# A change to a kernel

A Trainium2 kernel in raw Bass. Each change is traced through the code before it is run; then its result is given, and at the end why.

## The inputs

From the reference program:

~~~python
kernel_name = 'mk_perceiver_d1_seqx_r8_d3f6a2'
~~~

The reference program's inputs, by name, type and shape:

~~~text
x: float32 [1, 128, 512]
ctx_4096: float32 [1, 2048, 512]
mask_BxSxS2_ff0: float32 [1, 128, 2048]
L0_xattn_wq: float32 [512, 4096]
L0_xattn_wk: float32 [512, 1024]
L0_xattn_wv: float32 [512, 1024]
L0_xattn_wo: float32 [4096, 512]
L0_attn_in_proj_w: float32 [18560, 512]
L0_attn_conv_w: float32 [10240, 1, 4]
L0_attn_conv_b: float32 [10240]
L0_attn_dt_bias: float32 [128]
L0_attn_A_log: float32 [128]
L0_attn_D: float32 [128]
L0_attn_norm_weight: float32 [8192]
L0_attn_out_proj_w: float32 [512, 8192]
L0_ffn_weight_quantized: int32 [131072]
L0_ffn_weight_scales: float32 [512, 32]
L0_ffn_weight_zero_points: int32 [512, 32]
L0_ffn_bias: float32 [512]
~~~

## The kernel

This version passes the check below. Parts that the changes do not touch are left out, as marked.

~~~python
from contextlib import ExitStack
import numpy as np
import concourse.bass as bass
from concourse import mybir
F32 = mybir.dt.float32
F32R = mybir.dt.float32r
I32 = mybir.dt.int32
ALU = mybir.AluOpType
ACT = mybir.ActivationFunctionType
X_AXIS = mybir.AxisListType.X
P = 128
DM = 512
KC = DM // P
SK = 2048
KB = SK // 512
KT = SK // P
G = 8
HG = 4
DH = 128
INTER = 8192
CH = INTER // 512
HC = 8
PH = 64
NS = 128
MH = 128
TAPS = 4
BCC = 4
XT_TILES = INTER // P + 4 * BCC
NG = 8
QG = 32
EPS = 1e-5
LOWEST = -3.4028234663852886e38
def at_least(eng, sem, count):
    if not isinstance(count, int) or count > 0:
        eng.wait_ge(sem, count)
def keep_wait_apart(eng):
    eng.nop(nofuse=True)
def build(nc, x, mask, ctx_t, rope_k_cos, rope_k_sin, rope_q_cos, rope_q_sin, wk, wv, wq, wo, w_dt, w_bc,
          w_hs, w_gate, w_out, conv_w, conv_b, dt_bias, a_log, d_skip, norm_w, q_packed, q_scale, q_zero,
          q_bias, out):
    with ExitStack() as whole:
        def sb(name, shape, dt=F32, scope=whole):
            return scope.enter_context(nc.sbuf_tensor(name, shape, dt))
        xres = sb("xres", [P, DM])
        xn = sb("xn", [P, DM])
        xnT = sb("xnT", [P, KC, P])
        ident = sb("ident", [P, P])
        ones = sb("ones", [P, P])
        upper = sb("upper", [P, P])
# ... lines 50 to 109 left out
        w_dt_sb = sb("w_dt_sb", [P, KC, MH], F32, mam)
# ... lines 111 to 114 left out
        dtb_bc = sb("dtb_bc", [P, MH], F32, mam)
# ... lines 116 to 126 left out
        bc_acc = sb("bc_acc", [P, 4 * BCC, P], F32, pre)
        bc_act = sb("bc_act", [P, 4 * BCC, P], F32, pre)
# ... lines 129 to 133 left out
        gm = sb("gm", [P, G, P], F32, mam)
        dt_x = sb("dt_x", [P, MH], F32, mam)
        dt_t = sb("dt_t", [P, 4, MH], F32, mam)
        dt = sb("dt", [P, MH], F32, mam)
        a_dt = sb("a_dt", [P, MH], F32, mam)
        x_dt = sb("x_dt", [P, 2, HC, PH], F32, mam)
        x_skip = sb("x_skip", [P, 2, 512], F32, mam)
        gate = sb("gate", [P, 2, 512], F32, mam)
# ... lines 142 to 144 left out
        pre = ExitStack()
        steps = sb("steps", [P, 2, HC, P], F32, pre)
        pre.close()
        m_t = sb("m_t", [P, 2, HC, P], F32, mam)
        y_gT_hi = sb("y_gT_hi", [P, 4, P], F32R, mam)
        y_gT_lo = sb("y_gT_lo", [P, 4, P], F32R, mam)
        square_sum = sb("square_sum", [P, 2], F32, mam)
        ms = sb("ms", [P, 1], F32, mam)
        ms_eps = sb("ms_eps", [P, 1], F32, mam)
        group_scale = sb("group_scale", [P, 1], F32, mam)
        mam.close()
        bank = [whole.enter_context(nc.psum_tensor(f"bank{i}", [P, 512], F32)) for i in range(8)]
        ring_a = bank[0:4]
        ring_b = bank[4:6]
        pv_bank, oq_bank = bank[6], bank[7]
        names = """consts_ready x_in mask_in tables_in bias_in wk_in wv_in wq_in wo_in out_stored
            norm_stats norm_agg norm_eps norm_rstd xn_ready xnT_mm xnT_ready
            ctx_hi_ready ctx_lo_ready wk_hi_ready wk_lo_ready wv_hi_ready wv_lo_ready
            kproj_ready krope_mul krope_add k_hi_ready k_lo_ready
            qproj_ready qrope_mul qrope_add qT_mm qT_hi_ready qT_lo_ready
            vproj_ready v_copied vT_mm v_hi_ready v_lo_ready
            scores_ready scores_masked neg_max_ready probs_ready pT_mm pt_hi_ready pt_lo_ready pv_ready
            inv_sum_ready diag_ready bcast_mm bcast_ready attn_out_ready oproj_ready res_added
            small_in dequant_in dt_in gate_in0 gate_in1 hs_in0 hs_in1 wout_in0 wout_in1
            dt_mm dt_step dt_act neg_a a_dt_ready bc_mm bc_tap bc_conv bc_act_ready steps_even steps_odd segsum_mm decay_ready
            g_mm gm_ready digits_ready digits_off weights_ready wT_mm wT_ready
            hs_mm hs_tap hs_conv hs_act hsT_mm x_ready m_ready gate_mm gate_act y_mm y_sum y_gated square_ready
            xnT_hi_ready xnT_lo_ready gate_hi_ready gate_lo_ready wout_hi_ready wout_lo_ready
            ygT_mm ygT_hi_ready ygT_lo_ready out_mm ms_sum ms_eps_ready scale_ready out_added
            ffn_mm ffn_bias""".split()
        s = {n: whole.enter_context(nc.semaphore(n)) for n in names}
        ctx_in = [whole.enter_context(nc.semaphore(f"ctx_in{b}")) for b in range(KB)]
        rope_k_in = [whole.enter_context(nc.semaphore(f"rope_k_in{b}")) for b in range(KB)]
        gate_in, hs_in, wout_in = ([s[f"{n}{i}"] for i in range(2)] for n in ("gate_in", "hs_in", "wout_in"))
        tap_chain = whole.enter_context(nc.semaphore("tap_chain"))
# ... lines 180 to 182 left out
        def _(sp):
# ... lines 184 to 209 left out
            for i in range(BCC):
                ring, sem = (w_gate_sb, gate_in) if i < 2 else (w_out_sb, wout_in)
                sp.dma_start(ring[:, i % 2, :, :], w_bc[i]).then_inc(sem[i % 2], 16)
            sp.wait_ge(s["res_added"], G)
            sp.dma_start(w_dt_sb[:, :, :], w_dt).then_inc(s["dt_in"], 16)
            for dst, src in ((dtb_bc, dt_bias), (alog_bc, a_log), (d_bc, d_skip)):
                sp.dma_start(dst[:, :], src.partition_broadcast(P)).then_inc(s["small_in"], 16)
            sp.dma_start(cw[:, :, :], conv_w).then_inc(s["small_in"], 16)
            sp.dma_start(cb[:, :], conv_b).then_inc(s["small_in"], 16)
# ... lines 219 to 224 left out
            for i in range(2):
                sp.wait_ge(s["bc_mm"], i + 1)
                sp.dma_start(w_gate_sb[:, i, :, :], w_gate[i]).then_inc(gate_in[i], 16)
            for i in range(2):
                sp.wait_ge(s["bc_mm"], i + 3)
                sp.dma_start(w_out_sb[:, i, :, :], w_out[i]).then_inc(wout_in[i], 16)
            def refill(n, i, hs, gate, out_w):
# ... lines 232 to 255 left out
        def _(pe):
            def pairs(dst, left_hi, left_lo, right_hi, right_lo, first, last):
                pe.matmul(dst, left_hi, right_hi, start=first, stop=False)
                pe.matmul(dst, left_hi, right_lo, start=False, stop=False)
                return pe.matmul(dst, left_lo, right_hi, start=False, stop=last)
            def transpose_norm(n):
                pe.wait_ge(s["xn_ready"], n)
                for c in range(KC):
                    last = pe.transpose(oq_bank[:, c * P:(c + 1) * P], xn[:, c * P:(c + 1) * P], ident[:, :])
                last.then_inc(s["xnT_mm"], 1)
            def first_head(g):
                return isinstance(g, int) and g == 0
# ... lines 268 to 279 left out
            def project_q(g):
                pe.wait_ge(s["wq_in"], 16 * (g + 1))
                if first_head(g):
                    pe.wait_ge(s["xnT_ready"], 1)
                for c in range(KC):
                    last = pe.matmul(oq_bank[:, :], xnT[:, c, :], wq_sb[:, c, :], start=c == 0, stop=c == KC - 1)
                last.then_inc(s["qproj_ready"], 1)
            def transpose_q(g):
                pe.wait_ge(s["qrope_add"], g + 1)
                if not first_head(g):
                    pe.wait_ge(s["v_lo_ready"], KB * g - 1)
                for h in range(HG):
                    last = pe.transpose(ring_b[0][:, h * P:(h + 1) * P], rope_a[:, 0, h * P:(h + 1) * P], ident[:, :])
                last.then_inc(s["qT_mm"], 1)
            def project_qk_and_half_v(g):
                project_q(g)
                project_k_block(g, 0)
                transpose_q(g)
                for b in range(1, KB):
                    project_k_block(g, b)
                project_v_block(g, 0)
                project_v_block(g, 1)
            def project_v_block(g, b):
                if b == 0:
                    pe.wait_ge(s["wv_lo_ready"], g + 1)
                pe.wait_ge(s["krope_mul"], KB * g + b + 1)
                for c in range(KC):
                    last = pairs(ring_a[b][:, :], wv_hi[:, c, :], wv_lo[:, c, :],
                                 ctx_hi[:, c, b * 512:(b + 1) * 512], ctx_lo[:, c, b * 512:(b + 1) * 512],
                                 c == 0, c == KC - 1)
                last.then_inc(s["vproj_ready"], 1)
# ... lines 311 to 325 left out
            def scores(g):
                pe.wait_ge(s["qT_lo_ready"], g + 1)
                for h in range(HG):
                    for b in range(KB):
# ... lines 330 to 335 left out
                        pairs(ring_a[b][:, :], qT_hi[:, h, :], qT_lo[:, h, :], k_hi[:, b * 512:(b + 1) * 512],
                              k_lo[:, b * 512:(b + 1) * 512], True, True).then_inc(s["scores_ready"], 1)
                    if h == 0:
                        transpose_v_block(g, KB - 1)
# ... lines 340 to 366 left out
            def project_out(g):
                pe.wait_ge(s["wo_in"], 16 * (g + 1))
                pe.wait_ge(s["attn_out_ready"], g + 1)
                for h in range(HG):
                    last = pe.matmul(oq_bank[:, :], probs[:, 1, h * P:(h + 1) * P], wo_sb[:, h, :],
                                     start=h == 0, stop=h == HG - 1)
                last.then_inc(s["oproj_ready"], 1)
# ... lines 374 to 387 left out
            transpose_v_block(0, 2)
            with pe.Fori(0, G - 1) as g:
                scores(g)
                project_qk_and_half_v(g + 1)
                attend(g, False)
                transpose_v_block(g + 1, 0)
                project_v_block(g + 1, 3)
                transpose_v_block(g + 1, 1)
                project_out(g)
                transpose_v_block(g + 1, 2)
            scores(G - 1)
            attend(G - 1, True)
            project_out(G - 1)
            transpose_norm(2)
            pe.wait_ge(s["xnT_ready"], 2)
            pe.wait_ge(s["dt_in"], 16)
            for c in range(KC):
                last = pe.matmul(bank[0][:, 0:MH], xnT[:, c, :], w_dt_sb[:, c, :], start=c == 0, stop=c == KC - 1)
            last.then_inc(s["dt_mm"], 1)
            def project_transposed(dst, w, done):
                for t in range(4):
                    for c in range(KC):
                        last = pe.matmul(dst[:, t * P:(t + 1) * P], w[:, c, t * P:(t + 1) * P], xnT[:, c, :],
                                         start=c == 0, stop=c == KC - 1)
                last.then_inc(done, 1)
            for i in range(BCC):
                ring, sem = (w_gate_sb, gate_in) if i < 2 else (w_out_sb, wout_in)
                pe.wait_ge(sem[i % 2], 16)
                project_transposed(bank[1 + i], ring[:, i % 2, :, :], s["bc_mm"])
            def segment_sums(n):
                for i in range(2):
                    pe.wait_ge(s["steps_odd" if i else "steps_even"], n + 1)
                    if i == 1:
                        pe.wait_ge(s["dt_step"], 1)
                    at_least(pe, s["decay_ready"], 2 * n + i - 1)
                    for j in range(2):
                        dst = bank[(5 + 2 * i + j) % 8]
                        last = pe.matmul(dst[:, :], below[:, :],
                                         steps[:, i, 4 * j:4 * j + 4, :].rearrange("p h l -> p (h l)"),
                                         start=True, stop=True)
                    last.then_inc(s["segsum_mm"], 1)
            segment_sums(0)
            with pe.Fori(1, CH // 2) as n:
                segment_sums(n)
            pe.wait_ge(s["bc_act_ready"], BCC)
            pe.wait_ge(s["decay_ready"], CH)
            for g in range(G):
                last = pe.matmul(bank[5 + g // 4][:, (g % 4) * P:(g % 4 + 1) * P], bc_act[:, g, :], bc_act[:, 8 + g, :],
                                 start=True, stop=True)
            last.then_inc(s["g_mm"], 1)
            def hs_step(n, i):
                pe.wait_ge(hs_in[i], 16 * n + 16)
                if not (isinstance(n, int) and n == 0):
                    pe.wait_ge(s["hs_conv"], 12 * (2 * n + i - 1))
                project_transposed(bank[i], w_hs_sb[:, i, :, :], s["hs_mm"])
            def out_step(n, i):
                pe.wait_ge(s["wout_lo_ready"], 2 * n + i + 1)
                pe.wait_ge(s["ygT_lo_ready"], 4 * (2 * n + i + 1))
                if i == 0:
                    at_least(pe, s["out_added"], n)
                for t in range(4):
                    last = pairs(bank[6][:, :], y_gT_hi[:, t, :], y_gT_lo[:, t, :], w_out_hi[:, i, t, :],
                                 w_out_lo[:, i, t, :], i == 0 and t == 0, i == 1 and t == 3)
                last.then_inc(s["out_mm"], 1)
            def chunk_step(n, i, first, last_chunk):
                c = 2 * n + i
                if not last_chunk:
                    hs_step(n + i, 1 - i)
                pe.wait_ge(s["hs_act"], c + 1)
                at_least(pe, s["x_ready"], c)
                for t in range(4):
                    last = pe.transpose(bank[3][:, t * P:(t + 1) * P], hsT[:, i, t, :], ident[:, :])
                last.then_inc(s["hsT_mm"], 1)
                pe.wait_ge(s["gate_lo_ready"], c + 1)
                at_least(pe, s["gate_act"], c)
                for k in range(KC):
                    last = pairs(bank[2][:, :], xnT_hi[:, k, :], xnT_lo[:, k, :], w_gate_hi[:, k, :],
                                 w_gate_lo[:, i, k, :], k == 0, k == KC - 1)
                last.then_inc(s["gate_mm"], 1)
                pe.wait_ge(s["x_ready"], c + 1)
                pe.wait_ge(s["m_ready"], c + 1)
                at_least(pe, s["y_sum"], c)
                for h in range(HC):
                    last = pe.matmul(bank[4][:, h * PH:(h + 1) * PH], m_t[:, i, h, :], x_dt[:, i, h, :],
                                     start=True, stop=True)
                last.then_inc(s["y_mm"], 1)
                if not first:
                    out_step(n + i - 1, 1 - i)
                pe.wait_ge(s["y_gated"], c + 1)
                if not (isinstance(n, int) and n == 0 and i == 0):
                    pe.wait_ge(s["ygT_lo_ready"], 4 * c)
                for t in range(4):
                    last = pe.transpose(bank[5][:, t * P:(t + 1) * P], y[:, i, t * P:(t + 1) * P], ident[:, :])
                last.then_inc(s["ygT_mm"], 1)
            hs_step(0, 0)
            pe.wait_ge(s["gm_ready"], 2)
            chunk_step(0, 0, True, False)
            chunk_step(0, 1, False, False)
            with pe.Fori(1, CH // 2 - 1) as n:
                chunk_step(n, 0, False, False)
                chunk_step(n, 1, False, False)
            chunk_step(CH // 2 - 1, 0, False, False)
            chunk_step(CH // 2 - 1, 1, False, True)
            out_step(CH // 2 - 1, 1)
            pe.wait_ge(s["weights_ready"], 1)
            for c in range(KC):
                for o in range(KC):
                    last = pe.transpose(bank[c][:, o * P:(o + 1) * P], weights[:, o, c * P:(c + 1) * P],
# ... lines 496 to 500 left out
            for c in range(KC):
                last = pe.matmul(bank[4][:, :], xnT[:, c, :], wT[:, c, :], start=c == 0, stop=c == KC - 1)
            last.then_inc(s["ffn_mm"], 1)
        @block.scalar
        def _(act):
            act.wait_ge(s["xnT_mm"], 1)
            act.activation(xnT[:, :, :].rearrange("p c t -> p (c t)"), oq_bank[:, :], ACT.Copy).then_inc(s["xnT_ready"], 1)
            def q_high(g):
                act.wait_ge(s["qT_mm"], g + 1)
                act.activation(qT_hi[:, :, :].rearrange("p h t -> p (h t)"), ring_b[0][:, :], ACT.Copy)\
                    .then_inc(s["qT_hi_ready"], 1)
            def k_high(g, b):
                act.wait_ge(s["krope_add"], KB * g + b + 1)
                act.activation(k_hi[:, b * 512:(b + 1) * 512], rope_a[:, (b + 1) % 2, :], ACT.Copy)\
                    .then_inc(s["k_hi_ready"], 1)
            def q_and_k_high(g):
                k_high(g, 0)
                q_high(g)
                for b in range(1, KB):
                    k_high(g, b)
            def v_copy(g, b):
                act.wait_ge(s["vproj_ready"], KB * g + max(b, 2 * (b % 2)) + 1)
                act.wait_ge(s["krope_add"], KB * g + KB)
                if b >= 2:
                    act.wait_ge(s["vT_mm"], KB * g + b - 1)
                act.activation(rope_b[:, b % 2, :], ring_a[b][:, :], ACT.Copy).then_inc(s["v_copied"], 1)
            def v_high(g, b):
                act.wait_ge(s["vT_mm"], KB * g + b + 1)
                act.activation(v_hi[:, 4 * b:4 * b + 4, :].rearrange("p t d -> p (t d)"), ring_b[b % 2][:, :],
                               ACT.Copy).then_inc(s["v_hi_ready"], 1)
            def v_rest(g):
                for b in range(KB - 1):
                    v_high(g, b)
                    if b + 2 < KB:
                        v_copy(g, b + 2)
            def exps(g):
                for h in range(HG):
                    act.wait_ge(s["neg_max_ready"], HG * g + h + 1)
                    act.activation(probs[:, h, :], probs[:, h, :], ACT.Exp, bias=neg_max[:, h:h + 1],
                                   accum_out=row_sum[:, h:h + 1]).then_inc(s["probs_ready"], 1)
            def pt_high(g, last_head):
                for t in range(KT):
                    if t == 2:
                        act.wait_ge(s["k_lo_ready"], KB * (g + (1 if last_head else 2)))
                    act.wait_ge(s["pT_mm"], KT * g + t + 1)
                    act.activation(pt_hi[t % 3], ring_b[(t + 1) % 2][:, :], ACT.Copy).then_inc(s["pt_hi_ready"], 1)
                if not last_head:
                    v_copy(g + 1, 1)
                act.wait_ge(s["bcast_mm"], g + 1)
                act.activation(probs[:, 2, 0:512], ring_b[1][:, :], ACT.Copy).then_inc(s["bcast_ready"], 1)
            def ctx_high(b):
                act.wait_ge(ctx_in[b], 16)
                act.activation(ctx_hi[:, :, b * 512:(b + 1) * 512], ctx_raw[:, b, :, :], ACT.Copy)\
                    .then_inc(s["ctx_hi_ready"], 1)
# ... lines 555 to 565 left out
            v_rest(0)
            with act.Fori(0, G - 1) as g:
                v_high(g, KB - 1)
                exps(g)
# ... lines 570 to 574 left out
            exps(G - 1)
            pt_high(G - 1, True)
            act.wait_ge(s["xnT_mm"], 2)
            act.activation(xnT[:, :, :].rearrange("p c t -> p (c t)"), oq_bank[:, :], ACT.Copy).then_inc(s["xnT_ready"], 1)
            act.wait_ge(s["xnT_ready"], 2)
            act.activation(xnT_hi[:, :, :], xnT[:, :, :], ACT.Copy).then_inc(s["xnT_hi_ready"], 1)
            act.wait_ge(s["small_in"], 96)
            act.activation(alog_bc[:, :], alog_bc[:, :], ACT.Exp).then_inc(s["neg_a"], 1)
            act.wait_ge(s["dt_step"], 2)
            act.activation(dt_t[:, 1, :], dt_t[:, 0, :], ACT.Exp).then_inc(s["dt_act"], 1)
            act.wait_ge(s["dt_act"], 1)
            act.activation(dt_t[:, 2, :], dt_t[:, 1, :], ACT.Ln, bias=1.0).then_inc(s["dt_act"], 1)
            for i in range(BCC):
                act.wait_ge(s["bc_mm"], i + 1)
                for t in range(4):
                    tile = 4 * i + t
                    act.activation(bc_acc[:, tile, :], bank[1 + i][:, t * P:(t + 1) * P], ACT.Identity,
                                   bias=cb[:, INTER // P + tile:INTER // P + tile + 1],
                                   scale=cw[:, INTER // P + tile, 3:4]).then_inc(s["bc_tap"], 1)
            with act.Fori(0, CH // 2) as n:
                for i in range(2):
                    act.wait_ge(s["segsum_mm"], 2 * n + i + 1)
                    for j in range(2):
                        src = bank[(5 + 2 * i + j) % 8]
                        last = act.activation(
                            decay[:, bass.ds(16 * n + 8 * i + 4 * j, 4), :].rearrange("p h l -> p (h l)"),
                            src[:, :], ACT.Exp)
                    last.then_inc(s["decay_ready"], 1)
            for i in range(BCC):
                act.wait_ge(s["bc_conv"], 4 * (i + 1))
                act.activation(bc_act[:, 4 * i:4 * i + 4, :].rearrange("p t l -> p (t l)"),
                               bc_acc[:, 4 * i:4 * i + 4, :].rearrange("p t l -> p (t l)"), ACT.Silu)\
                    .then_inc(s["bc_act_ready"], 1)
            def gate_high(n, i):
                act.wait_ge(gate_in[i], 16 * n + 32)
                act.activation(w_gate_hi[:, :, :], w_gate_sb[:, i, :, :], ACT.Copy).then_inc(s["gate_hi_ready"], 1)
            def out_high(n, i):
                act.wait_ge(wout_in[i], 16 * n + 32)
                if isinstance(n, int) and n == 0:
                    if i == 0:
                        act.wait_ge(s["g_mm"], 1)
                else:
                    act.wait_ge(s["out_mm"], 2 * n + i - 1)
                act.activation(w_out_hi[:, i, :, :], w_out_sb[:, i, :, :], ACT.Copy).then_inc(s["wout_hi_ready"], 1)
            def tap_step(n, i):
                c = 2 * n + i
                act.wait_ge(s["hs_mm"], c + 1)
                if not (isinstance(n, int) and n == 0):
                    act.wait_ge(s["hs_act"], c - 1)
                for t in range(4):
                    act.activation(conv[:, i, t, :], bank[i][:, t * P:(t + 1) * P], ACT.Identity,
                                   bias=cb[:, bass.ds(4 * c + t, 1)],
                                   scale=cw[:, bass.ds(4 * c + t, 1), 3:4].rearrange("p a b -> p (a b)"))\
                        .then_inc(s["hs_tap"], 1)
            def silu_step(n, i):
                c = 2 * n + i
                act.wait_ge(s["hs_conv"], 12 * (c + 1))
                if not (isinstance(n, int) and n == 0):
                    act.wait_ge(s["hsT_mm"], c - 1)
                act.activation(hsT[:, i, :, :].rearrange("p t l -> p (t l)"),
                               conv[:, i, :, :].rearrange("p t l -> p (t l)"), ACT.Silu).then_inc(s["hs_act"], 1)
            def chunk_act(n, i, last_chunk):
                c = 2 * n + i
                if not last_chunk:
                    tap_step(n + i, 1 - i)
                act.wait_ge(s["gate_mm"], c + 1)
                if not (isinstance(n, int) and n == 0):
                    act.wait_ge(s["y_gated"], c - 1)
                act.activation(gate[:, i, :], bank[2][:, :], ACT.Silu).then_inc(s["gate_act"], 1)
                if not last_chunk:
                    gate_high(n + i, 1 - i)
                    silu_step(n + i, 1 - i)
                out_high(n, i)
                act.wait_ge(s["y_gated"], c + 1)
                if i == 0:
                    at_least(act, s["ms_sum"], n)
                if not (isinstance(n, int) and n == 0 and i == 0):
                    act.wait_ge(s["square_ready"], c)
                act.activation(bank[7][:, :], y[:, i, :], ACT.Square, accum_out=square_sum[:, i:i + 1])\
                    .then_inc(s["square_ready"], 1)
                act.wait_ge(s["ygT_mm"], c + 1)
                at_least(act, s["out_mm"], c)
                for t in range(4):
                    act.activation(y_gT_hi[:, t, :], bank[5][:, t * P:(t + 1) * P], ACT.Identity,
                                   scale=nw[:, bass.ds(4 * c + t, 1)]).then_inc(s["ygT_hi_ready"], 1)
            act.wait_ge(s["bc_act_ready"], BCC)
            gate_high(0, 0)
            tap_step(0, 0)
            silu_step(0, 0)
            chunk_act(0, 0, False)
            chunk_act(0, 1, False)
            with act.Fori(1, CH // 2 - 1) as n:
                chunk_act(n, 0, False)
                chunk_act(n, 1, False)
            chunk_act(CH // 2 - 1, 0, False)
            chunk_act(CH // 2 - 1, 1, True)
            for c in range(KC):
                act.wait_ge(s["wT_mm"], c + 1)
                act.activation(wT[:, c, :], bank[c][:, :], ACT.Copy).then_inc(s["wT_ready"], 1)
            act.wait_ge(s["xnT_mm"], 3)
            act.activation(xnT[:, :, :].rearrange("p c t -> p (c t)"), oq_bank[:, :], ACT.Copy).then_inc(s["xnT_ready"], 1)
        @block.vector
        def _(dve):
            def layer_norm(n):
                dve.bn_stats(stats[:, :], xres[:, :]).then_inc(s["norm_stats"], 1)
                dve.wait_ge(s["norm_stats"], n)
                dve.bn_aggr(mean_var[:, :], stats[:, :]).then_inc(s["norm_agg"], 1)
                dve.wait_ge(s["norm_rstd"], n)
                dve.tensor_scalar(xn[:, :], xres[:, :], mean_var[:, 0:1], rstd[:, 0:1], ALU.subtract, ALU.mult)\
                    .then_inc(s["xn_ready"], 1)
            def k_rotate(g, b):
# ... lines 686 to 689 left out
                if b >= 2:
                    dve.wait_ge(s["k_lo_ready"], KB * g + b - 1)
                dve.tensor_tensor(rope_a[:, slot, :], ring_a[b][:, :], cos_k[:, blk], ALU.mult)
                dve.tensor_tensor(rope_b[0:64, slot, :], ring_a[b][64:128, :], sin_k[64:128, blk], ALU.mult)
                dve.tensor_tensor(rope_b[64:128, slot, :], ring_a[b][0:64, :], sin_k[0:64, blk], ALU.mult)\
                    .then_inc(s["krope_mul"], 1)
# ... lines 696 to 698 left out
            def q_rotate(g):
# ... lines 700 to 709 left out
                dve.scalar_tensor_tensor(qb[:, :, 0, :], q[:, :, 1, :], -1.0, sin, ALU.mult, ALU.mult)
                dve.tensor_tensor(qb[:, :, 1, :], q[:, :, 0, :], sin, ALU.mult).then_inc(s["qrope_mul"], 1)
                dve.wait_ge(s["qrope_mul"], g + 1)
                dve.tensor_tensor(rope_a[:, 0, :], rope_a[:, 0, :], rope_b[:, 0, :], ALU.add).then_inc(s["qrope_add"], 1)
            def q_low(g):
                dve.wait_ge(s["qT_hi_ready"], g + 1)
                dve.tensor_tensor(qT_lo[:, :, :].rearrange("p h t -> p (h t)"), ring_b[0][:, :],
                                  qT_hi[:, :, :].rearrange("p h t -> p (h t)").bitcast(F32), ALU.subtract)\
                    .then_inc(s["qT_lo_ready"], 1)
            def q_and_k(g):
                q_rotate(g)
                k_rotate(g, 0)
                k_rotate(g, 1)
                q_low(g)
                k_rotate(g, 2)
                k_rotate(g, 3)
            def v_low(g, b):
                dve.wait_ge(s["v_hi_ready"], KB * g + b + 1)
                dve.tensor_tensor(v_lo[:, 4 * b:4 * b + 4, :].rearrange("p t d -> p (t d)"), ring_b[b % 2][:, :],
                                  v_hi[:, 4 * b:4 * b + 4, :].rearrange("p t d -> p (t d)").bitcast(F32),
                                  ALU.subtract).then_inc(s["v_lo_ready"], 1)
# ... lines 731 to 745 left out
            def pt_low(g):
                for t in range(KT):
                    dve.wait_ge(s["pt_hi_ready"], KT * g + t + 1)
                    dve.tensor_tensor(pt_lo[t % 3], ring_b[(t + 1) % 2][:, :], pt_hi[t % 3].bitcast(F32), ALU.subtract)\
                        .then_inc(s["pt_lo_ready"], 1)
            def normalise(g):
                dve.wait_ge(s["probs_ready"], HG * (g + 1))
                dve.reciprocal(inv_sum[:, :], row_sum[:, :]).then_inc(s["inv_sum_ready"], 1)
                dve.wait_ge(s["inv_sum_ready"], g + 1)
                dve.wait_ge(s["pT_mm"], KT * (g + 1))
                dve.tensor_tensor(probs[:, 0, 0:512].rearrange("p (h t) -> p h t", h=HG),
                                  ident[:, :].unsqueeze(1).broadcast_to([P, HG, P]),
                                  inv_sum[:, :].unsqueeze(2).broadcast_to([P, HG, P]), ALU.mult)\
                    .then_inc(s["diag_ready"], 1)
            def scale_out(g):
                dve.wait_ge(s["bcast_ready"], g + 1)
                dve.wait_ge(s["pv_ready"], g + 1)
                dve.tensor_tensor(probs[:, 1, 0:512], pv_bank[:, :], probs[:, 2, 0:512], ALU.mult)\
                    .then_inc(s["attn_out_ready"], 1)
            def add_out(g):
                dve.wait_ge(s["oproj_ready"], g + 1)
                dve.tensor_tensor(xres[:, :], xres[:, :], oq_bank[:, :], ALU.add).then_inc(s["res_added"], 1)
                dve.wait_ge(s["res_added"], g + 1)
            dve.wait_ge(s["x_in"], 16)
            layer_norm(1)
            def ctx_low(b):
                dve.wait_ge(s["ctx_hi_ready"], b + 1)
                dve.tensor_tensor(ctx_lo[:, :, b * 512:(b + 1) * 512], ctx_raw[:, b, :, :],
                                  ctx_hi[:, :, b * 512:(b + 1) * 512].bitcast(F32), ALU.subtract)\
                    .then_inc(s["ctx_lo_ready"], 1)
            def first_k_rotate(b):
                dve.wait_ge(rope_k_in[b], 32)
                k_rotate(0, b)
# ... lines 779 to 789 left out
            for b in range(KB - 1):
                v_low(0, b)
            with dve.Fori(0, G - 1) as g:
                mask_scores(g)
                q_and_k(g + 1)
# ... lines 795 to 797 left out
                v_low(g + 1, 0)
                v_low(g + 1, 1)
                add_out(g)
                v_low(g + 1, 2)
            mask_scores(G - 1)
            pt_low(G - 1)
            normalise(G - 1)
            scale_out(G - 1)
            add_out(G - 1)
            layer_norm(2)
            dve.wait_ge(s["small_in"], 96)
            dve.wait_ge(s["dt_mm"], 1)
            dve.tensor_tensor(dt_x[:, :], bank[0][:, 0:MH], dtb_bc[:, :], ALU.add).then_inc(s["dt_step"], 1)
            dve.wait_ge(s["dt_step"], 1)
            dve.scalar_tensor_tensor(dt_t[:, 0, :], dt_x[:, :], -1.0, dt_x[:, :], ALU.mult, ALU.min)\
                .then_inc(s["dt_step"], 1)
            dve.wait_ge(s["xnT_hi_ready"], 1)
            dve.tensor_tensor(xnT_lo[:, :, :], xnT[:, :, :], xnT_hi[:, :, :].bitcast(F32), ALU.subtract)\
                .then_inc(s["xnT_lo_ready"], 1)
            dve.wait_ge(s["dt_act"], 1)
            dve.tensor_scalar(dt[:, :], dt_t[:, 1, :], 1.0, -1.0, ALU.add, ALU.add).then_inc(s["dt_step"], 1)
            dve.wait_ge(s["dt_step"], 3)
            dve.tensor_scalar(dt_t[:, 3, :], dt[:, :], 0.0, None, ALU.is_equal).then_inc(s["dt_step"], 1)
            dve.wait_ge(s["dt_step"], 4)
            dve.tensor_tensor(dt[:, :], dt[:, :], dt_t[:, 3, :], ALU.add).then_inc(s["dt_step"], 1)
            dve.wait_ge(s["dt_step"], 5)
            dve.reciprocal(dt[:, :], dt[:, :]).then_inc(s["dt_step"], 1)
            dve.wait_ge(s["dt_step"], 6)
            dve.wait_ge(s["dt_act"], 2)
            dve.tensor_tensor(dt_t[:, 2, :], dt_t[:, 2, :], dt[:, :], ALU.mult).then_inc(s["dt_step"], 1)
            dve.wait_ge(s["dt_step"], 7)
            dve.tensor_tensor(dt_t[:, 2, :], dt_t[:, 2, :], dt_t[:, 3, :], ALU.add).then_inc(s["dt_step"], 1)
            dve.wait_ge(s["dt_step"], 8)
            dve.tensor_tensor(dt_t[:, 2, :], dt_t[:, 2, :], dt_t[:, 1, :], ALU.mult).then_inc(s["dt_step"], 1)
            dve.wait_ge(s["dt_step"], 9)
            dve.scalar_tensor_tensor(dt[:, :], dt_x[:, :], 0.0, dt_t[:, 2, :], ALU.max, ALU.add)\
                .then_inc(s["dt_step"], 1)
            dve.wait_ge(s["dt_step"], 10)
            dve.wait_ge(s["neg_a"], 1)
            dve.scalar_tensor_tensor(a_dt[:, :], dt[:, :], -1.0, alog_bc[:, :], ALU.mult, ALU.mult)\
                .then_inc(s["a_dt_ready"], 1)
            dve.wait_ge(s["a_dt_ready"], 1)
            def steps_chunk(n):
                if not (isinstance(n, int) and n == 0):
                    dve.wait_ge(s["segsum_mm"], 2 * n - 1)
                dve.tensor_tensor(steps[:, 0, :, :], upper[:, :].unsqueeze(1).broadcast_to([P, HC, P]),
                                  a_dt[:, bass.ds(2 * HC * n, HC)].unsqueeze(2).broadcast_to([P, HC, P]), ALU.mult)\
                    .then_inc(s["steps_even"], 1)
            def bc_taps(i, steps_of):
                dve.wait_ge(s["bc_tap"], 4 * (i + 1))
                for k in range(1, TAPS):
                    if k > 1:
                        dve.wait_ge(tap_chain, 4 * (2 * i + k - 1))
                    for t in range(4):
                        tile = 4 * i + t
                        dve.scalar_tensor_tensor(
                            bc_acc[:, tile, k:], bank[1 + i][:, t * P:t * P + P - k],
                            cw[:, INTER // P + tile, TAPS - 1 - k:TAPS - k], bc_acc[:, tile, k:], ALU.mult, ALU.add)\
                            .then_inc(tap_chain if k < TAPS - 1 else s["bc_conv"], 1)
                    if k - 1 < len(steps_of):
                        steps_chunk(steps_of[k - 1])
            steps_chunk(0)
            bc_taps(0, [1, 2])
            bc_taps(1, [3, 4])
            bc_taps(2, [5, 6])
            bc_taps(3, [7])
            dve.wait_ge(s["g_mm"], 1)
            for j in range(2):
                dve.tensor_tensor(gm[:, 4 * j:4 * j + 4, :],
                                  bank[5 + j][:, :].rearrange("p (g l) -> p g l", g=4),
                                  upper[:, :].unsqueeze(1).broadcast_to([P, 4, P]), ALU.mult).then_inc(s["gm_ready"], 1)
            def digits_of_weights():
                dve.wait_ge(s["dequant_in"], 48)
                dve.wait_ge(s["m_ready"], CH)
                dve.tensor_scalar(digits[:, :, :, 0], packed[:, :, :], 15, None, ALU.bitwise_and)\
                    .then_inc(s["digits_ready"], 1)
                dve.tensor_scalar(digits[:, :, :, 1], packed[:, :, :], 4, None, ALU.arith_shift_right)\
                    .then_inc(s["digits_ready"], 1)
            def subtract_zeros():
                dve.wait_ge(s["digits_ready"], 2)
                for o in range(KC):
                    dve.tensor_tensor(weights[:, o, :].rearrange("p (g k) -> p g k", g=QG),
                                      digits[:, o, :, :].rearrange("p (g k) two -> p g (k two)", g=QG),
                                      zero_sb[:, o, :].unsqueeze(2).broadcast_to([P, QG, DM // QG]), ALU.subtract)\
                        .then_inc(s["digits_off"], 1)
            def scale_weights():
                dve.wait_ge(s["digits_off"], KC)
                for o in range(KC):
                    last = dve.tensor_tensor(weights[:, o, :].rearrange("p (g k) -> p g k", g=QG),
                                             weights[:, o, :].rearrange("p (g k) -> p g k", g=QG),
                                             scale_sb[:, o, :].unsqueeze(2).broadcast_to([P, QG, DM // QG]), ALU.mult)
                last.then_inc(s["weights_ready"], 1)
            def gate_low(n, i):
                dve.wait_ge(s["gate_hi_ready"], 2 * n + i + 1)
                dve.tensor_tensor(w_gate_lo[:, i, :, :], w_gate_sb[:, i, :, :], w_gate_hi[:, :, :].bitcast(F32),
                                  ALU.subtract).then_inc(s["gate_lo_ready"], 1)
            def ygT_low(n, i):
                c = 2 * n + i
                dve.wait_ge(s["ygT_hi_ready"], 4 * (c + 1))
                for t in range(4):
                    dve.scalar_tensor_tensor(y_gT_lo[:, t, :], bank[5][:, t * P:(t + 1) * P],
                                             nw[:, bass.ds(4 * c + t, 1)], y_gT_hi[:, t, :].bitcast(F32),
                                             ALU.mult, ALU.subtract).then_inc(s["ygT_lo_ready"], 1)
            def conv_step(n, i):
                c = 2 * n + i
                dve.wait_ge(s["hs_tap"], 4 * (c + 1))
                for k in range(1, TAPS):
                    if k > 1:
                        dve.wait_ge(s["hs_conv"], 12 * c + 4 * (k - 1))
                    for t in range(4):
                        w = cw[:, bass.ds(4 * c + t, 1), TAPS - 1 - k:TAPS - k].rearrange("p a b -> p (a b)")
                        dve.scalar_tensor_tensor(conv[:, i, t, k:], bank[i][:, t * P:t * P + P - k], w,
                                                 conv[:, i, t, k:], ALU.mult, ALU.add).then_inc(s["hs_conv"], 1)
            def add_group(n):
                dve.wait_ge(s["out_mm"], 2 * (n + 1))
                dve.wait_ge(s["scale_ready"], n + 1)
                dve.scalar_tensor_tensor(xres[:, :], bank[6][:, :], group_scale[:, 0:1], xres[:, :], ALU.mult, ALU.add)\
                    .then_inc(s["out_added"], 1)
                dve.wait_ge(s["out_added"], n + 1)
            def chunk_dve(n, i, first_group, last_chunk):
                c = 2 * n + i
                dve.wait_ge(s["hsT_mm"], c + 1)
                if not first_group:
                    dve.wait_ge(s["y_mm"], c - 1)
                hs = bank[3][:, :].rearrange("p (h d) -> p h d", h=HC)
                dve.tensor_tensor(x_dt[:, i, :, :], hs, dt[:, bass.ds(HC * c, HC)].unsqueeze(2)
                                  .broadcast_to([P, HC, PH]), ALU.mult)
                dve.tensor_tensor(x_skip[:, i, :].rearrange("p (h d) -> p h d", h=HC), hs,
                                  d_bc[:, bass.ds(HC * c, HC)].unsqueeze(2).broadcast_to([P, HC, PH]), ALU.mult)\
                    .then_inc(s["x_ready"], 1)
                if last_chunk:
                    digits_of_weights()
                else:
                    conv_step(n + i, 1 - i)
                dve.wait_ge(s["y_mm"], c + 1)
                dve.wait_ge(s["x_ready"], c + 1)
                if not first_group:
                    dve.wait_ge(s["ygT_mm"], c - 1)
                    dve.wait_ge(s["square_ready"], c - 1)
                dve.tensor_tensor(y[:, i, :], bank[4][:, :], x_skip[:, i, :], ALU.add).then_inc(s["y_sum"], 1)
                dve.wait_ge(s["y_sum"], c + 1)
                dve.wait_ge(s["gate_act"], c + 1)
                dve.tensor_tensor(y[:, i, :], y[:, i, :], gate[:, i, :], ALU.mult).then_inc(s["y_gated"], 1)
                if last_chunk:
                    subtract_zeros()
                else:
                    gate_low(n + i, 1 - i)
                ygT_low(n, i)
                if i == 0 and not first_group:
                    add_group(n - 1)
            gate_low(0, 0)
            conv_step(0, 0)
            chunk_dve(0, 0, True, False)
            chunk_dve(0, 1, True, False)
            with dve.Fori(1, CH // 2 - 1) as n:
                chunk_dve(n, 0, False, False)
                chunk_dve(n, 1, False, False)
            chunk_dve(CH // 2 - 1, 0, False, False)
            chunk_dve(CH // 2 - 1, 1, False, True)
            scale_weights()
            add_group(CH // 2 - 1)
            layer_norm(3)
            dve.wait_ge(s["xn_ready"], 3)
            dve.wait_ge(s["bias_in"], 16)
            dve.tensor_tensor(xres[:, :], xres[:, :], bias_bc[:, :], ALU.add).then_inc(s["ffn_bias"], 1)
            dve.wait_ge(s["ffn_bias"], 1)
            dve.wait_ge(s["ffn_mm"], 1)
            dve.tensor_tensor(xres[:, :], xres[:, :], bank[4][:, :], ALU.add).then_inc(s["ffn_bias"], 1)
        @block.gpsimd
        def _(pool):
            def norm_scale(n):
                pool.wait_ge(s["norm_agg"], n)
                pool.tensor_scalar(var_eps[:, :], mean_var[:, 1:2], EPS, None, ALU.add).then_inc(s["norm_eps"], 1)
                pool.wait_ge(s["norm_eps"], n)
                pool.tensor_tensor(rstd[:, :], var_eps[:, :], half_neg[:, :], ALU.pow).then_inc(s["norm_rstd"], 1)
            def split_weight(raw, hi, lo, arrived, hi_done, lo_done, g):
                pool.wait_ge(arrived, 16 * (g + 1))
                keep_wait_apart(pool)
                pool.tensor_copy(hi[:, :, :], raw[:, :, :]).then_inc(hi_done, 1)
                pool.wait_ge(hi_done, g + 1)
                pool.tensor_tensor(lo[:, :, :], raw[:, :, :], hi[:, :, :].bitcast(F32), ALU.subtract)\
                    .then_inc(lo_done, 1)
            def k_low(g):
                for b in range(KB):
                    blk = slice(b * 512, (b + 1) * 512)
                    pool.wait_ge(s["k_hi_ready"], KB * g + b + 1)
                    pool.tensor_tensor(k_lo[:, blk], rope_a[:, (b + 1) % 2, :], k_hi[:, blk].bitcast(F32), ALU.subtract)\
                        .then_inc(s["k_lo_ready"], 1)
            def split_weights(g):
                split_weight(wk_raw, wk_hi, wk_lo, s["wk_in"], s["wk_hi_ready"], s["wk_lo_ready"], g)
                split_weight(wv_raw, wv_hi, wv_lo, s["wv_in"], s["wv_hi_ready"], s["wv_lo_ready"], g)
# ... lines 989 to 991 left out
            pool.affine_select(out=ident[:, :], in_=ones[:, :], compare_op=ALU.is_equal, fill=0.0, base=0,
                               pattern=[[-1, P]], channel_multiplier=1).then_inc(s["consts_ready"], 1)
            pool.affine_select(out=upper[:, :], in_=ones[:, :], compare_op=ALU.is_ge, fill=0.0, base=0,
                               pattern=[[1, P]], channel_multiplier=-1).then_inc(s["consts_ready"], 1)
            pool.affine_select(out=below[:, :], in_=ones[:, :], compare_op=ALU.is_gt, fill=0.0, base=0,
                               pattern=[[-1, P]], channel_multiplier=1).then_inc(s["consts_ready"], 1)
            norm_scale(1)
            split_weights(0)
            k_low(0)
            with pool.Fori(1, G) as g:
                split_weights(g)
                k_low(g)
            norm_scale(2)
            pool.wait_ge(s["a_dt_ready"], 1)
            for n in range(CH // 2):
                if n > 0:
                    pool.wait_ge(s["segsum_mm"], 2 * n)
                pool.tensor_tensor(steps[:, 1, :, :], upper[:, :].unsqueeze(1).broadcast_to([P, HC, P]),
                                   a_dt[:, (2 * n + 1) * HC:(2 * n + 2) * HC].unsqueeze(2).broadcast_to([P, HC, P]),
                                   ALU.mult).then_inc(s["steps_odd"], 1)
            def out_low(n, i):
                pool.wait_ge(s["wout_hi_ready"], 2 * n + i + 1)
                pool.tensor_tensor(w_out_lo[:, i, :, :], w_out_sb[:, i, :, :], w_out_hi[:, i, :, :].bitcast(F32),
                                   ALU.subtract).then_inc(s["wout_lo_ready"], 1)
            def decay_products(n, i):
                c = 2 * n + i
                if isinstance(n, int) and n == 0:
                    pool.wait_ge(s["gm_ready"], 2)
                    pool.wait_ge(s["decay_ready"], CH)
                else:
                    pool.wait_ge(s["y_mm"], c - 1)
                pool.tensor_tensor(m_t[:, i, :, :], decay[:, bass.ds(HC * c, HC), :], gm[:, :, :], ALU.mult)\
                    .then_inc(s["m_ready"], 1)
            def group_norm(n):
                pool.wait_ge(s["square_ready"], 2 * (n + 1))
                pool.tensor_tensor(ms[:, :], square_sum[:, 0:1], square_sum[:, 1:2], ALU.add).then_inc(s["ms_sum"], 1)
                pool.wait_ge(s["ms_sum"], n + 1)
                keep_wait_apart(pool)
                pool.tensor_scalar(ms_eps[:, :], ms[:, :], NG / INTER, EPS, ALU.mult, ALU.add)\
                    .then_inc(s["ms_eps_ready"], 1)
                pool.wait_ge(s["ms_eps_ready"], n + 1)
# ... lines 1033 to 1035 left out
            decay_products(0, 1)
            with pool.Fori(1, CH // 2) as n:
                decay_products(n, 0)
                out_low(n - 1, 0)
# ... lines 1040 to 1046 left out
_F = np.float32
def _rope_tables():
    freq = _F(1.0) / _F(10000.0) ** (np.arange(0, DH, 2, dtype=_F) / _F(DH))
    angle = np.arange(SK, dtype=_F)[:, None] * freq[None, :].astype(_F)
    cos, sin = np.cos(angle.astype(np.float64)), np.sin(angle.astype(np.float64))
    k_cos = np.concatenate([cos.T, cos.T]).astype(_F)
    k_sin = np.concatenate([sin.T, -sin.T]).astype(_F)
    q_scale = 1.0 / np.sqrt(float(DH))
    return k_cos, k_sin, (cos[:P] * q_scale).astype(_F), (sin[:P] * q_scale).astype(_F)
def kernel(**inputs):
# ... lines 1057 to 1059 left out
    def by_input(w, columns):
        return w.reshape(KC, P, -1, columns).transpose(2, 1, 0, 3)
# ... lines 1062 to 1091 left out
    for name, v in laid.items():
        arrays[f"in_{name}"] = v = np.ascontiguousarray(v)
        args.append(nc.dram_tensor(f"in_{name}", v.shape, mybir.dt.from_np(v.dtype), kind="ExternalInput").ap())
    args.append(nc.dram_tensor("out_x", (P, DM), F32, kind="ExternalOutput").ap())
# ... lines 1096 to 1099 left out
~~~

## The check

Each version is built for the chip and then run in the instruction-level simulator with its race detector on. The run must end, and the outputs must be finite and agree with the reference within bounds. A version can fail by a data race, a semaphore race, a deadlock, NaN or inf, wrong values, a read of memory that it has not written, or a refusal by the build. The simulator fills memory that was never written with NaN and refuses most reads of bytes that still belong to an earlier tile.

## Change 1, to the kernel above

~~~diff
--- before.py
+++ after.py
@@ -157,6 +157,9 @@
         ring_a = bank[0:4]
         ring_b = bank[4:6]
         pv_bank, oq_bank = bank[6], bank[7]
+        dt_bank = bank[1]
+        bc_bank = [bank[0], bank[2], bank[3], bank[4]]
+        segsum_bank = [bank[5], bank[6], bank[7], bank[1]]
         names = """consts_ready x_in mask_in tables_in bias_in wk_in wv_in wq_in wo_in out_stored
             norm_stats norm_agg norm_eps norm_rstd xn_ready xnT_mm xnT_ready
             ctx_hi_ready ctx_lo_ready wk_hi_ready wk_lo_ready wv_hi_ready wv_lo_ready
@@ -402,7 +405,7 @@
             pe.wait_ge(s["xnT_ready"], 2)
             pe.wait_ge(s["dt_in"], 16)
             for c in range(KC):
-                last = pe.matmul(bank[0][:, 0:MH], xnT[:, c, :], w_dt_sb[:, c, :], start=c == 0, stop=c == KC - 1)
+                last = pe.matmul(dt_bank[:, 0:MH], xnT[:, c, :], w_dt_sb[:, c, :], start=c == 0, stop=c == KC - 1)
             last.then_inc(s["dt_mm"], 1)
             def project_transposed(dst, w, done):
                 for t in range(4):
@@ -413,7 +416,7 @@
             for i in range(BCC):
                 ring, sem = (w_gate_sb, gate_in) if i < 2 else (w_out_sb, wout_in)
                 pe.wait_ge(sem[i % 2], 16)
-                project_transposed(bank[1 + i], ring[:, i % 2, :, :], s["bc_mm"])
+                project_transposed(bc_bank[i], ring[:, i % 2, :, :], s["bc_mm"])
             def segment_sums(n):
                 for i in range(2):
                     pe.wait_ge(s["steps_odd" if i else "steps_even"], n + 1)
@@ -421,7 +424,7 @@
                         pe.wait_ge(s["dt_step"], 1)
                     at_least(pe, s["decay_ready"], 2 * n + i - 1)
                     for j in range(2):
-                        dst = bank[(5 + 2 * i + j) % 8]
+                        dst = segsum_bank[2 * i + j]
                         last = pe.matmul(dst[:, :], below[:, :],
                                          steps[:, i, 4 * j:4 * j + 4, :].rearrange("p h l -> p (h l)"),
                                          start=True, stop=True)
@@ -429,12 +432,6 @@
             segment_sums(0)
             with pe.Fori(1, CH // 2) as n:
                 segment_sums(n)
-            pe.wait_ge(s["bc_act_ready"], BCC)
-            pe.wait_ge(s["decay_ready"], CH)
-            for g in range(G):
-                last = pe.matmul(bank[5 + g // 4][:, (g % 4) * P:(g % 4 + 1) * P], bc_act[:, g, :], bc_act[:, 8 + g, :],
-                                 start=True, stop=True)
-            last.then_inc(s["g_mm"], 1)
             def hs_step(n, i):
                 pe.wait_ge(hs_in[i], 16 * n + 16)
                 if not (isinstance(n, int) and n == 0):
@@ -479,7 +476,15 @@
                 for t in range(4):
                     last = pe.transpose(bank[5][:, t * P:(t + 1) * P], y[:, i, t * P:(t + 1) * P], ident[:, :])
                 last.then_inc(s["ygT_mm"], 1)
+            pe.wait_ge(s["bc_tap"], 4)
+            pe.wait_ge(s["bc_conv"], 4)
             hs_step(0, 0)
+            pe.wait_ge(s["bc_act_ready"], BCC)
+            pe.wait_ge(s["decay_ready"], CH)
+            for g in range(G):
+                last = pe.matmul(bank[5 + g // 4][:, (g % 4) * P:(g % 4 + 1) * P], bc_act[:, g, :], bc_act[:, 8 + g, :],
+                                 start=True, stop=True)
+            last.then_inc(s["g_mm"], 1)
             pe.wait_ge(s["gm_ready"], 2)
             chunk_step(0, 0, True, False)
             chunk_step(0, 1, False, False)
@@ -588,18 +593,20 @@
                 act.wait_ge(s["bc_mm"], i + 1)
                 for t in range(4):
                     tile = 4 * i + t
-                    act.activation(bc_acc[:, tile, :], bank[1 + i][:, t * P:(t + 1) * P], ACT.Identity,
+                    act.activation(bc_acc[:, tile, :], bc_bank[i][:, t * P:(t + 1) * P], ACT.Identity,
                                    bias=cb[:, INTER // P + tile:INTER // P + tile + 1],
                                    scale=cw[:, INTER // P + tile, 3:4]).then_inc(s["bc_tap"], 1)
-            with act.Fori(0, CH // 2) as n:
+            def decays(n):
                 for i in range(2):
                     act.wait_ge(s["segsum_mm"], 2 * n + i + 1)
                     for j in range(2):
-                        src = bank[(5 + 2 * i + j) % 8]
                         last = act.activation(
                             decay[:, bass.ds(16 * n + 8 * i + 4 * j, 4), :].rearrange("p h l -> p (h l)"),
-                            src[:, :], ACT.Exp)
+                            segsum_bank[2 * i + j][:, :], ACT.Exp)
                     last.then_inc(s["decay_ready"], 1)
+            decays(0)
+            with act.Fori(1, CH // 2) as n:
+                decays(n)
             for i in range(BCC):
                 act.wait_ge(s["bc_conv"], 4 * (i + 1))
                 act.activation(bc_act[:, 4 * i:4 * i + 4, :].rearrange("p t l -> p (t l)"),
@@ -657,9 +664,9 @@
                 for t in range(4):
                     act.activation(y_gT_hi[:, t, :], bank[5][:, t * P:(t + 1) * P], ACT.Identity,
                                    scale=nw[:, bass.ds(4 * c + t, 1)]).then_inc(s["ygT_hi_ready"], 1)
+            tap_step(0, 0)
             act.wait_ge(s["bc_act_ready"], BCC)
             gate_high(0, 0)
-            tap_step(0, 0)
             silu_step(0, 0)
             chunk_act(0, 0, False)
             chunk_act(0, 1, False)
@@ -807,7 +814,7 @@
             layer_norm(2)
             dve.wait_ge(s["small_in"], 96)
             dve.wait_ge(s["dt_mm"], 1)
-            dve.tensor_tensor(dt_x[:, :], bank[0][:, 0:MH], dtb_bc[:, :], ALU.add).then_inc(s["dt_step"], 1)
+            dve.tensor_tensor(dt_x[:, :], dt_bank[:, 0:MH], dtb_bc[:, :], ALU.add).then_inc(s["dt_step"], 1)
             dve.wait_ge(s["dt_step"], 1)
             dve.scalar_tensor_tensor(dt_t[:, 0, :], dt_x[:, :], -1.0, dt_x[:, :], ALU.mult, ALU.min)\
                 .then_inc(s["dt_step"], 1)
@@ -851,7 +858,7 @@
                     for t in range(4):
                         tile = 4 * i + t
                         dve.scalar_tensor_tensor(
-                            bc_acc[:, tile, k:], bank[1 + i][:, t * P:t * P + P - k],
+                            bc_acc[:, tile, k:], bc_bank[i][:, t * P:t * P + P - k],
                             cw[:, INTER // P + tile, TAPS - 1 - k:TAPS - k], bc_acc[:, tile, k:], ALU.mult, ALU.add)\
                             .then_inc(tap_chain if k < TAPS - 1 else s["bc_conv"], 1)
                     if k - 1 < len(steps_of):
@@ -893,8 +900,8 @@
                                   ALU.subtract).then_inc(s["gate_lo_ready"], 1)
             def ygT_low(n, i):
                 c = 2 * n + i
-                dve.wait_ge(s["ygT_hi_ready"], 4 * (c + 1))
                 for t in range(4):
+                    dve.wait_ge(s["ygT_hi_ready"], 4 * c + t + 1)
                     dve.scalar_tensor_tensor(y_gT_lo[:, t, :], bank[5][:, t * P:(t + 1) * P],
                                              nw[:, bass.ds(4 * c + t, 1)], y_gT_hi[:, t, :].bitcast(F32),
                                              ALU.mult, ALU.subtract).then_inc(s["ygT_lo_ready"], 1)
@@ -945,8 +952,8 @@
                 ygT_low(n, i)
                 if i == 0 and not first_group:
                     add_group(n - 1)
+            conv_step(0, 0)
             gate_low(0, 0)
-            conv_step(0, 0)
             chunk_dve(0, 0, True, False)
             chunk_dve(0, 1, True, False)
             with dve.Fori(1, CH // 2 - 1) as n:
~~~

### Trace

1. Hunks in order.
 - Names: `dt_bank = bank[1]`, `bc_bank = [0,2,3,4]`, `segsum_bank = [5,6,7,1]`.
 - PE: the dt product goes from bank 0 to bank 1.
 - PE: `project_transposed` goes to `bc_bank[i]` (was 1..4).
 - PE: segment sums go to 5,6,7,1 (was 5,6,7,0).
 - PE: the eight `g_mm` products move behind `hs_step(0, 0)`. New waits are `bc_tap` 4 and `bc_conv` 4.
 - ACT: taps read `bc_bank[i]`; the decay loop is peeled into `decays(0)` and `Fori(1, CH // 2)`.
 - ACT: `tap_step(0, 0)` moves before the `bc_act_ready` wait.
 - DVE: dt and `bc_taps` follow the new banks.
 - DVE: `ygT_low` waits per tile on `4 * c + t + 1`.
 - DVE: `conv_step(0, 0)` and `gate_low(0, 0)` swap.

2. Does the dt write into bank 1 meet an old reader? PE passes `pe.wait_ge(s["xnT_ready"], 2)`, which hangs on `xn_ready` 2, issued after `add_out(G - 1)` and its waits on the last head. The last printed ACT copies of ring_a belong to earlier V blocks. The readers of banks 0 to 3 in `mask_scores` are partly left out, but that work feeds `probs_ready`, and `normalise` waits for all of it. Banks 0 and 1 are both released there.

3. Does segment sum i=1, j=1 at n=0 overwrite dt in bank 1? PE waits `dt_step` 1, incremented by the DVE add that reads `dt_bank[:, 0:MH]`. At n=1, i=1 the wait is `decay_ready` 2, and at n=7 it is 14; each covers the same pair's previous ACT read. At n=1, i=0 it is 1. The pairs 5,6 and 7,1 therefore stay ordered. Bank 7 was last read by the ACT copy behind `xnT_ready` 2.

4. The bc projections write banks 0,2,3,4, while DVE may still read dt from bank 1: different banks. Each ACT tap waits `bc_mm` i+1; each DVE tap waits `bc_tap` 4(i+1). All three consumers use `bc_bank[i]`, so no old name is left behind.

5. Is the peeled decay loop complete? `decays(0)` waits `segsum_mm` 1 and 2; n=1 waits 3 and 4; n=7 waits 15 and 16. Decay offsets are 0..15, 16..31, ..., 112..127. The total of `decay_ready` is 16 = CH, as PE and Pool expect.

6. Can early `hs_step(0, 0)` overwrite bank 0 before the bc readers finish? The four ACT taps of i=0 bring `bc_tap` to 4. DVE k=1 and k=2 raise `tap_chain` to 8, and k=3 waits for 8 before its four `bc_conv` increments. `bc_conv` 4 therefore covers all readers of bank 0. Segment sums no longer touch bank 0.

7. Does chunk 0 enter any bank too soon? `hs_step(0, 1)` writes bank 1 with no `hs_conv` wait, but PE has passed `decay_ready` 16, so ACT's last Exp from bank 1 is done. Banks 2,3,4 are behind `bc_act_ready` 4, which rests on `bc_conv` 16. `hs_step(1, 0)` waits `hs_conv` 12, the whole of `conv_step(0, 0)`. Banks 5 and 6 are behind `gm_ready` 2.

8. Is there a cycle from the moves? ACT finishes taps, decays and the bc Silu, then waits `hs_mm` 1. PE gives it after `bc_conv` 4, without needing a later ACT operation. PE then waits `bc_act_ready` 4, given before `tap_step`. DVE waits `g_mm` 1, then `hs_tap` 4, then `gate_hi_ready` 1; ACT supplies the last two in that order. `hs_in[0]` comes from SP lines partly left out; no printed line ties it to `g_mm`.

9. Does moving `tap_step(0, 0)` lose an SBUF order? It writes `conv` before `g_mm`, whereas formerly `hs_mm` followed `g_mm` on PE. The allocation of `conv` is left out. `bc_acc` and `bc_act` are in the `pre` scope and something is laid over them, and `tap_step` on ACT now follows the bc Silu of all four groups in program order only. Whether `conv` shares bytes with `bc_act`, which PE would still be reading, is not printed. No finding can rest on it. `w_gate_hi` stays behind `bc_act_ready`, and `w_out_hi` stays behind `g_mm`.

10. The DVE swap: `conv_step(0, 0)` reads bank 0 after `hs_tap` 4, all four ACT reads of that bank. `gate_low(0, 0)` only subtracts SBUF tiles. Neither depends on the other.

11. Now `ygT_low`. For c=0 ACT waits `ygT_mm` 1 and runs four activations, each reading `bank[5][:, t * P:(t + 1) * P]` and incrementing `ygT_hi_ready`: 1,2,3,4. Formerly DVE waited 4, so ACT had finished all reads of bank 5. Now DVE waits 1 and reads bank 5 columns 0..127. Does any line hold ACT's t=1 read of bank 5, columns 128..255, away from that? ACT has no wait inside its `for t in range(4)` loop. DVE's wait for 2 comes only before its own t=1 read. Nothing orders ACT t=1 against DVE t=0.

12. Are the data values safe by address? `y_gT_hi[:, t, :]` is complete at count 4c+t+1, on an in-order ACT queue, and the slices are disjoint. By bytes there is no fault. By bank there is one: 512 fp32 make one 2 KiB bank, and all four slices are in it on all four quadrants. The Trainium skill's PSUM page states that ScalarE reading and VectorE reading one bank × quadrant at once raises `PSUM_COLLISION`, disjoint columns included, with wrong data in the readers.

13. Is this limited to a rare schedule? At c=1 DVE waits 5 while ACT goes on to its second to fourth tiles; at c=15 it waits 61 likewise. ACT issues t=1 directly behind t=0, and DVE's t=0 wakes on t=0's completion. If DVE reaches `ygT_low` early, the accesses overlap; if `gate_low` delays it, they remain unordered. Other hand-offs printed, such as `bc_tap` 4(i+1), `hs_tap` 4(c+1) and `v_hi_ready`, release a bank only after ACT has left it.

14. Does PE also suffer? The next `ygT` transposes wait `ygT_lo_ready` 4c, and each DVE tile needs its ACT tile, so bank 5 is not rewritten early. `out_step` waits the full 4(c+1). These counts hold.

15. Weighing: bank renaming, the early hidden-state projection and the queue order all close on printed waits, apart from the unseen place of `conv`. The one ordering removed without replacement is on bank 5 between ACT and DVE, in each of the 16 chunks. Values would agree by address, so the failure depends on a detector that counts read against read in one bank as a conflict. The forecast is a PSUM bank conflict in `ygT_low`, first at chunk 0, with a pass as the alternative if only overlapping bytes or writes are judged.

Verdict before the run: it fails with a data race (chance of passing: 45 in 100).

### Result

The version failed with a data race.

~~~text
PsumBankConflict: PSUM bank conflict (core 0): DVE READ(bank5) and the earlier Activation READ(bank5) both use PSUM bank 5, partitions 0-31, and nothing orders them: the earlier instruction is Activation instruction #353 and engine DVE is only synchronized with Activation instructions through #350.
Prior Instruction I-1961 : ACT Activation out=[dt.float32r@y_gT_hi_set+384:[[512, 128], [1, 128]]] in=[dt.float32@bank5_set+384:[[512, 128], [1, 128]], 0, dt.float32@nw_set+3:[[64, 128], [1, 1]], 0] func=ActivationFunctionType.Identity  update:S[ygT_hi_ready]++1
Current Instruction I-2809 : DVE TensorScalarPtr wait:S[ygT_hi_ready]>=1 out=[dt.float32r@y_gT_lo_set:[[512, 128], [1, 128]]] in=[dt.float32@bank5_set:[[512, 128], [1, 128]], dt.float32@nw_set:[[64, 128], [1, 1]], dt.float32@y_gT_hi_set:[[512, 128], [1, 128]]] op0=AluOpType.mult reverse0=False op1=AluOpType.subtract reverse1=False apply_transpose=False is_tensor_scalar_addr=False is_scalar_tensor_tensor=True is_tensor_tensor_scan=False negate_second_output=False  update:S[ygT_lo_ready]++1
~~~

## Trying a fix

Steps 11, 12 and 15 found this fault. DVE I-2809, `ygT_low` t=0, waits `ygT_hi_ready` >= 1 and reads bank 5 from column 0; Activation I-1961, at +384, is the t=3 read. DVE is synchronized only through #350, the t=0 activation, while t=3 is #353. One wait for `4 * (c + 1)` must precede the loop.

~~~diff
--- before.py
+++ after.py
@@ -901,6 +901,6 @@
             def ygT_low(n, i):
                 c = 2 * n + i
+                dve.wait_ge(s["ygT_hi_ready"], 4 * (c + 1))
                 for t in range(4):
-                    dve.wait_ge(s["ygT_hi_ready"], 4 * c + t + 1)
                     dve.scalar_tensor_tensor(y_gT_lo[:, t, :], bank[5][:, t * P:(t + 1) * P],
                                              nw[:, bass.ds(4 * c + t, 1)], y_gT_hi[:, t, :].bitcast(F32),
~~~

With the full count before the loop, all four Activation reads of bank 5 are complete before the first DVE read, in every chunk. The wait adds no cycle: Activation needs nothing from DVE inside its four tiles. The remaining risk is a fault later in the run or one that this first report hid, such as `conv` written early by `tap_step(0, 0)` over bytes whose allocation is left out. The bank renaming closes on printed waits, so a pass is likely. Chance of passing: 85 in 100.

The patched version passed the check.

The run confirms that the full count closes the bank 5 conflict, and the simulator reports no other fault; the patched version was not run on a chip. The patch cures the fault. It gives up the change's per-tile overlap in `ygT_low` and keeps the other hunks, none of which was tested alone. The forecast's "closes on printed waits" is too strong: step 2 rests partly on left-out `mask_scores` lines.

## Why change 1 failed

The rule that decides the case stands in the message and in the Trainium skill's PSUM page: two engines may not use one bank and 32-partition quadrant at once, reads against reads included. Before the change, the single full-count wait ahead of the loop protected these lines. On a chip, reads that overlap in time can raise `PSUM_COLLISION` and return wrong data; whether they overlap depends on timing (not run).

The trace in hindsight. Steps 11 and 12 decided it, and both hold. Step 11 took t=1 as its example where the message reports t=3; both are unordered in the same way. Step 15's doubt, whether the detector counts read against read, is settled: it does. Steps 2, 8 and 9 leaned on left-out lines (`mask_scores`, the SP loads, the place of `conv`). The patched version keeps the early `tap_step(0, 0)` and passed, so the check found no fault in the order that step 9 questioned; the allocation itself remains unprinted.

To carry over. When a wait for a whole group of PSUM reads is split into one wait per tile, check whether the tiles share a bank and a 32-partition quadrant. If they do, the count waited for before the first access there must cover the other engine's last access of the group to that bank and quadrant, unless other waits keep the two engines apart. This holds even if both only read and the columns are disjoint.
